# A change to a kernel

A Trainium2 kernel in raw Bass. Each change is traced through the code before it is run; then its result is given, and at the end why.

## The inputs

From the reference program:

~~~python
kernel_name = 'mk_decoder_preln_d1_seqx_r4_4657a9'
~~~

The reference program's inputs, by name, type and shape:

~~~text
x: float32 [8, 256, 512]
ctx_2048: float32 [8, 256, 512]
L0_attn_in_proj_w: float32 [10272, 512]
L0_attn_conv_w: float32 [6144, 1, 4]
L0_attn_conv_b: float32 [6144]
L0_attn_dt_bias: float32 [32]
L0_attn_A_log: float32 [32]
L0_attn_D: float32 [32]
L0_attn_norm_w: float32 [4096]
L0_attn_out_proj_w: float32 [512, 4096]
L0_ffn_gate_up_proj: float32 [4, 512, 1024]
L0_ffn_down_proj: float32 [4, 512, 512]
~~~

## The kernel

This version passes the check below. Parts that the changes do not touch are left out, as marked.

~~~python
from contextlib import ExitStack
import concourse.bass as bass
from concourse import mybir
F32 = mybir.dt.float32
F32R = mybir.dt.float32r
BF16 = mybir.dt.bfloat16
ALU = mybir.AluOpType
ACT = mybir.ActivationFunctionType
AX_X = mybir.AxisListType.X
P = 128
E = 512
KT = E // P
NB, S = 8, 256
TOK = NB * S
# ... lines 15 to 19 left out
G = 8
HPG = H // G
INNER = H * P
# ... lines 23 to 25 left out
CTAPS = 4
CP = CTAPS + 1
XH = 8
XD = S // XH
# ... lines 30 to 34 left out
def after(eng, sem, value):
    if isinstance(value, int) and value <= 0:
        return
    eng.wait_ge(sem, value)
def placed(eng, value):
    return value if isinstance(value, int) else eng.snap(value)
# ... lines 41 to 76 left out
def prepare(nc, sh, half):
    n = f"p{half}_"
    RING = 4
    with ExitStack() as ctx:
        def sb(name, shape, dt):
            return ctx.enter_context(nc.sbuf_tensor(n + name, shape, dt))
# ... lines 83 to 93 left out
        hi_ok, lo_ok = sh.sem(n + "hi_ready"), sh.sem(n + "lo_ready")
        with nc.Block() as block:
# ... lines 96 to 102 left out
            def _(pool):
                for i in range(2):
                    t = slice(i * HT // 2, (i + 1) * HT // 2)
# ... lines 106 to 108 left out
            def _(act):
                for t in range(HT):
                    act.wait_ge(turn_ok, t + 1)
                    act.activation(sh.x_hi[:, :, t * P:(t + 1) * P],
                                   turned[t % RING][:, :].rearrange("p (k c) -> p k c", k=KT),
                                   ACT.Copy).then_inc(hi_ok, 1)
            @block.vector
            def _(dve):
                for i in range(2):
# ... lines 118 to 125 left out
                    t = slice(half_tiles[0], half_tiles[-1] + 1)
                    dve.tensor_scalar(vare[:, t], mv[:, t, 1], LN_EPS, None, ALU.add).then_inc(vare_ok, 1)
                def lo(t):
                    dve.wait_ge(hi_ok, t + 1)
                    dve.tensor_tensor(sh.x_lo[:, :, t * P:(t + 1) * P],
                                      turned[t % RING][:, :].rearrange("p (k c) -> p k c", k=KT),
                                      sh.x_hi[:, :, t * P:(t + 1) * P].bitcast(F32),
                                      ALU.subtract).then_inc(lo_ok, 1)
                for t in range(HT):
                    dve.wait_ge(rstd_ok, 2 * t // HT + 1)
                    after(dve, turn_ok, t - RING + 1)
                    dve.tensor_scalar(xn[:, t % RING, :], x[:, t, :], mv[:, t, 0:1], rstd[:, t:t + 1],
                                      ALU.subtract, ALU.mult).then_inc(xn_ok, 1)
# ... lines 139 to 151 left out
class Finish:
    def __init__(self, nc, sh, ctx, half):
        n = f"f{half}_"
        def sb(name, shape, dt):
            return ctx.enter_context(nc.sbuf_tensor(n + name, shape, dt))
        self.sh, self.rows = sh, slice(half * HALF, (half + 1) * HALF)
# ... lines 158 to 171 left out
    def store_queries(self, sp):
        for i in range(2):
            sp.wait_ge(self.xn_ok, HT // 2 * (i + 1))
            t = slice(HT // 2 * i, HT // 2 * (i + 1))
# ... lines 176 to 192 left out
    def normalise(self, dve):
        dve.wait_ge(self.rstd_ok, 1)
        for t in range(HT):
            dve.tensor_scalar(self.xn[:, t, :], self.sh.acc[:, t, :], self.mv[:, t, 0:1], self.rstd[:, t:t + 1],
                              ALU.subtract, ALU.mult).then_inc(self.xn_ok, 1)
def in_proj(pe, bank, w_hi, w_lo, sh, q):
    t = slice(q * CHUNK, (q + 1) * CHUNK)
    for i, (w, x) in enumerate(((w_hi, sh.x_hi), (w_hi, sh.x_lo), (w_lo, sh.x_hi))):
        for k in range(KT):
            mm = pe.matmul(bank[:, :], w[:, k, :], x[:, k, t], start=(i == 0 and k == 0),
# ... lines 203 to 206 left out
def state_inputs(nc, sh, half):
# ... lines 208 to 210 left out
    with ExitStack() as ctx:
        def sb(name, shape, dt):
            return ctx.enter_context(nc.sbuf_tensor(n + name, shape, dt))
        def ps(name):
            return ctx.enter_context(nc.psum_tensor(n + name, [P, 512], F32))
        raw = sb("raw", [P, 2, 2, KT, P], F32)
# ... lines 217 to 251 left out
        csp_ok, cs_ok = sh.sem(n + "cumsum_ready"), sh.sem(n + "cumsum_copied")
# ... lines 253 to 255 left out
        before = Finish(nc, sh, ctx, half - 1) if half else None
        winv = sh.d_winT.rearrange("(k p) c -> p k c", p=P)
        def col(g, i):
            return 2 * INNER + i * G * P + g * P
        def cpar(g, i):
            return H + i * G + g
        def chunk(c):
            return slice(c % NQ * CHUNK, (c % NQ + 1) * CHUNK)
        def tokens(ap):
            return ap.rearrange("p (t h) -> p t h", h=H)
        with nc.Block() as block:
            @block.sync
            def _(sp):
                def load(g, r):
                    for i in range(2):
                        at = placed(sp, col(g, i))
                        after(sp, w_lo_ok, 2 * (g - 2) + i + 1)
                        sp.dma_start(raw[:, r, i, :, :], winv[:, :, bass.ds(at, P)]).then_inc(w_ld[r][i], 16)
                def store(g):
                    at = placed(sp, g)
                    sp.wait_ge(out_ok, 4 * (g + 1))
                    sp.dma_start(sh.d_cbt[bass.ds(at, 1), :, :].rearrange("g p c -> (g p) c"),
                                 cbt[:, :, :].rearrange("p b c -> p (b c)")).then_inc(cbt_st, 16)
                sp.dma_start(wdt[:, :, :], winv[:, :, 2 * INNER + 2 * G * P:]).then_inc(par_ld, 16)
# ... lines 280 to 290 left out
                sp.dma_start(sh.acc[:, :, :], sh.d_x.rearrange("(n p) e -> p n e", p=P)[
                    :, half * HT:(half + 1) * HT, :]).then_inc(acc_ld, 16)
                store(0)
                with sp.Fori(2, G // 2) as pair:
                    for r in range(2):
                        load(2 * pair + r, r)
                        store(2 * pair + r - 3)
                sp.wait_ge(chain, NCHAIN)
                sp.wait_ge(rows_set, 3)
                sp.dma_start(sh.d_seg[:, :, :], rows[:, :, :]).then_inc(rows_st, 16)
                for g in range(G - 3, G):
                    store(g)
                sp.wait_ge(cbt_st, 16 * G)
                sp.wait_ge(rows_st, 16)
                sp.wait_ge(acc_ld, 16)
            @block.gpsimd
            def _(pool):
                def low(g, r):
                    for i in range(2):
                        pool.wait_ge(w_hi_ok, 2 * g + i + 1)
                        pool.tensor_tensor(w_lo[:, r, i, :, :], raw[:, r, i, :, :],
                                           w_hi[:, r, i, :, :].bitcast(F32), ALU.subtract).then_inc(w_lo_ok, 1)
                pool.memset(tri[:, :, :], 1.0).then_inc(tri_ok, 1)
                low(0, 0)
                if before:
                    before.invert(pool)
                pool.wait_ge(tri_ok, 1)
                pool.affine_select(out=tri[:, 0, :], in_=tri[:, 0, :], compare_op=ALU.is_ge, fill=0.0,
                                   base=0, pattern=[[1, P]], channel_multiplier=-1).then_inc(tri_ok, 1)
                pool.affine_select(out=tri[:, 1, :], in_=tri[:, 1, :], compare_op=ALU.is_gt, fill=0.0,
                                   base=0, pattern=[[-1, P]], channel_multiplier=1).then_inc(tri_ok, 1)
                pool.memset(rows[:, 0:3, SEG_L:], 1.0).then_inc(rows_set, 1)
# ... lines 323 to 333 stand in the diff
                    pool.tensor_copy(rows[:, 3 + r, SEG_X:SEG_W], src[:, HALF:]).then_inc(chain, 1)
                    c += 2
                    pool.wait_ge(chain, c)
                    pool.tensor_tensor(rows[:, 3 + r, SEG_L:SEG_L + HALF], zero[:, :].broadcast_to([H, HALF]),
                                       rows[:, r, SEG_R:SEG_R + HALF], ALU.subtract).then_inc(chain, 1)
                    c += 1
                    if r < 2:
                        pool.tensor_tensor(dst[:, 0:HALF], src[:, 0:HALF], rows[:, r, SEG_R:SEG_R + HALF],
                                           ALU.subtract).then_inc(chain, 1)
                        pool.tensor_tensor(dst[:, HALF:], src[:, HALF:], rows[:, 3 + r, SEG_X:SEG_W],
                                           ALU.subtract).then_inc(chain, 1)
# ... lines 345 to 352 stand in the diff
            def _(pe):
                def products(g, r):
                    pe.wait_ge(bc_ok, NC * (g + 1))
                    for b in range(4):
                        t = b * S
                        pe.matmul(prod[b][:, 0:S], bc[:, r, 0, t:t + P], bc[:, r, 1, t:t + S], start=True, stop=True)
                        pe.matmul(prod[b][:, S:TRI], bc[:, r, 0, t + P:t + S], bc[:, r, 1, t + P:t + S],
                                  start=True, stop=True).then_inc(prod_ok, 1)
                def body(g, r, first=False, beside=lambda c: None):
                    for c in range(NC):
                        i, q = c // NQ, c % NQ
                        if q == 0:
                            pe.wait_ge(w_lo_ok, 2 * g + i + 1)
                        if not first:
                            pe.wait_ge(conv_ok, 3 * (NC * (g - 1) + c + 1))
                        in_proj(pe, pin[c], w_hi[:, r, i, :, :], w_lo[:, r, i, :, :], sh, q).then_inc(in_ok, 1)
                        beside(c)
                        if c == 2 and not first:
                            products(g - 1, 1 - r)
                def steps():
                    pe.wait_ge(wdtl_ok, 1)
                    for q in range(NQ):
                        for i, (w, x) in enumerate(((wdt_hi, sh.x_hi), (wdt_hi, sh.x_lo), (wdt_lo, sh.x_hi))):
                            for k in range(KT):
                                mm = pe.matmul(b_z[q][0:H, :], w[:, k, :], x[:, k, chunk(q)],
                                               start=(i == 0 and k == 0), stop=(i == 2 and k == KT - 1))
                        mm.then_inc(zp_ok, 1)
                def beside_first(c):
                    if c == 1:
                        pe.wait_ge(dt_ok, 1)
                        for t in range(HT):
                            mm = pe.transpose(b_dt[:, t * H:(t + 1) * H], dt[:, t * P:(t + 1) * P],
# ... lines 385 to 398 left out
                def beside_second(c):
                    if c == 2:
                        pe.wait_ge(cs_ok, 3)
# ... lines 402 to 404 left out
                with pe.Fori(1, G // 2) as pair:
                    for r in range(2):
                        body(2 * pair + r, r)
                products(G - 1, 1)
            @block.scalar
            def _(act):
                def split(g, r, i, load):
# ... lines 412 to 414 left out
                    act.activation(w_hi[:, r, i, :, :], raw[:, r, i, :, :], ACT.Copy).then_inc(w_hi_ok, 1)
# ... lines 416 to 419 left out
                def copy(g, b):
                    act.wait_ge(prod_ok, 4 * g + b + 1)
                    after(act, cbt_st, 16 * g)
                    act.activation(cbt[:, b, :], prod[b][:, 0:TRI], ACT.Copy).then_inc(out_ok, 1)
                def body(g, r, load, first=False, last=False):
                    for c in range(NC):
# ... lines 426 to 431 left out
                        act.activation(cb[:, c, :], pin[c][:, :], ACT.Identity,
                                       bias=sh.convp[:, bass.ds(j, 1), CTAPS],
                                       scale=sh.convp[:, bass.ds(j, 1), CTAPS - 1]).then_inc(tap_ok, 1)
                        if c:
                            tanh(g, r, c - 1)
                        elif not first:
# ... lines 438 to 443 left out
                        if c == NC - 1 and first:
                            for b in range(3):
                                act.wait_ge(csp_ok, b + 1)
                                act.activation(cs[:, 512 * b:512 * (b + 1)], b_cs[b][0:H, :], ACT.Copy).then_inc(
                                    cs_ok, 1)
                act.wait_ge(par_ld, 48)
                act.activation(wdt_hi[:, :, :], wdt[:, :, :], ACT.Copy).then_inc(wdt_ok, 1)
# ... lines 451 to 456 left out
                act.activation(az[:, :], az[:, :], ACT.Exp, scale=-1.0).then_inc(sp_ok, 1)
# ... lines 458 to 461 left out
                with act.Fori(1, G // 2 - 1) as pair:
                    body(2 * pair, 0, pair + 1)
                    body(2 * pair + 1, 1, pair + 2)
                body(G - 2, 0, G // 2)
                body(G - 1, 1, None, last=True)
                tanh(G - 1, 1, NC - 1)
                for b in range(4):
                    copy(G - 1, b)
            @block.vector
            def _(dve):
# ... lines 472 to 476 left out
                def body(g, r, first=False):
                    for c in range(NC):
# ... lines 479 to 489 left out
                        elif not first:
# ... lines 491 to 500 left out
                dve.tensor_tensor(wdt_lo[:, :, :], wdt[:, :, :], wdt_hi[:, :, :].bitcast(F32),
                                  ALU.subtract).then_inc(wdtl_ok, 1)
# ... lines 503 to 514 left out
                with dve.Fori(1, G // 2) as pair:
                    for r in range(2):
                        body(2 * pair + r, r)
                gated(G - 1, 1, NC - 1)
def state_space(nc, sh, half):
    n = f"s{half}_"
    NS = NQ * HPG
    NT = CHUNK // P
    NSTR = 3 * HPG
    RING = 4
# ... lines 525 to 531 left out
    SWAP = G // 2
    with ExitStack() as ctx:
        def sb(name, shape, dt):
            return ctx.enter_context(nc.sbuf_tensor(n + name, shape, dt))
        def ps(name):
            return ctx.enter_context(nc.psum_tensor(n + name, [P, 512], F32))
        raw = sb("raw", [P, RING, 512], F32)
# ... lines 539 to 564 left out
        scaled, hi_ok, lo_ok = sem("o_scaled"), sem("whi_ready"), sem("wlo_ready")
# ... lines 566 to 587 left out
        def known(first, s, d):
            return not first or s >= d
# ... lines 590 to 595 left out
        with nc.Block() as block:
            @block.sync
            def _(sp):
                def load(kind, t, g):
                    i = nth(kind, t, g)
                    slot = slot_of(kind, t)
                    at = placed(sp, head(g, t // 2) * P + (INNER if t % 2 == 0 else 0) if kind == "w" else
                                (HPG * g + t) * P * E)
                    if slot % 2 == 0:
                        after(sp, lo_ok, i - RING + 2)
                    if kind == "w":
                        sp.dma_start(raw[:, slot, :].rearrange("p (k c) -> p k c", k=KT),
                                     winv[:, :, bass.ds(at, P)]).then_inc(raw_ld[slot], 16)
                    else:
                        sp.dma_start(raw[:, slot, :], woutv[bass.ds(at, P * E)].rearrange("(p e) -> p e", e=E)).then_inc(
                            raw_ld[slot], 16)
                def load_seg(g, j, first):
                    at = placed(sp, HPG * g + j)
                    if not first:
                        sp.wait_ge(seg_ok, 2 * (NS * g - HPG + j + 1))
                    sp.dma_start(seg[32 * j:32 * j + 6, :],
                                 sh.d_seg[bass.ds(at, 1), :, :].rearrange("h r c -> (h r) c")).then_inc(
# ... lines 618 to 622 left out
                def step(g, s, first=False, last=False, tail=False, swap=False):
                    if tail:
# ... lines 625 to 641 left out
                walk(sp, step, NS, G, 0, swap=SWAP)
            @block.tensor
            def _(pe):
# ... lines 645 to 651 left out
                def project(g, u, s, i):
# ... lines 653 to 658 left out
                    t = slice(i * P, (i + 1) * P)
# ... lines 660 to 664 left out
                def exponents(k, g1, s1, fresh):
                    j, q = s1 % HPG, s1 // HPG
                    r = slice(32 * j, 32 * j + 6)
                    pe.wait_ge(seg_ld[j], 16 * (g1 + 1))
                    for b in range(2):
                        bank = b_seg[b]
# ... lines 671 to 673 left out
                        diag = bank[:, 0:2 * S].rearrange("p (a c) -> p a c", c=S)[:, :, 0:P]
                        pe.matmul(diag, sh.ident_b[:, :], sh.mask[:, :].unsqueeze(1).broadcast_to([P, 2, P]),
                                  start=True, stop=False, skip_group_check=True)
                        pe.matmul(bank[:, 0:P], seg[r, SEG_L + t:SEG_L + t + P], seg[r, t:t + P],
                                  start=False, stop=False, skip_group_check=True)
                        x = SEG_X + t // 2
                        pe.matmul(bank[:, P:S], seg[r, x:x + P], seg[r, t + P:t + S],
                                  start=False, stop=False, skip_group_check=True)
                        pe.matmul(bank[:, S:TRI], seg[r, SEG_L + t + P:SEG_L + t + S], seg[r, t + P:t + S],
                                  start=False, stop=True, skip_group_check=True).then_inc(seg_ok, 1)
                def step(g, s, first=False, last=False, tail=False):
                    k = NS * g + s
                    q = s // HPG
                    prev1 = known(first, s, 1) and not (tail and s >= 1)
                    if not tail:
                        pe.wait_ge(lo_ok, nth("w", 2 * (s % HPG) + 1, g) + 1)
                        if known(first, s, 2):
# ... lines 691 to 695 left out
                    if prev1:
                        g1, s1 = back(g, s, 1, NS)
                        pe.wait_ge(xs_ok, k)
                        if known(first, s, 2):
# ... lines 700 to 706 left out
                    if prev1:
                        if known(first, s, 2):
# ... lines 709 to 713 left out
                    if u is not None:
                        statistics(NS * G if tail else k, u)
                    for u, i in tiles(TILES, g, s, first):
                        project(g, u, s, i)
                    if known(first, s, 2) and not (tail and s >= 2):
# ... lines 719 to 721 left out
                        if known(first, s, 3):
# ... lines 723 to 731 left out
                walk(pe, step, NS, G, HPG + 2)
            @block.scalar
            def _(act):
                def split(kind, t, g, first):
                    i = nth(kind, t, g)
                    slot = slot_of(kind, t)
                    act.wait_ge(raw_ld[slot], 16 * (NSTR // RING * g + nth(kind, t, 0) // RING + 1))
                    if kind == "w":
# ... lines 740 to 742 left out
                        act.activation(w_hi[:, t, :, :], raw[:, slot, :].rearrange("p (k c) -> p k c", k=KT),
                                       ACT.Copy).then_inc(hi_ok, 1)
                    else:
                        if not first:
                            act.wait_ge(out_ok, NT * NQ * g)
                        act.activation(raw[:, slot, :], raw[:, slot, :], ACT.Copy,
                                       scale=sh.normw[:, bass.ds(HPG * g + t, 1)]).then_inc(scaled, 1)
                        act.wait_ge(scaled, HPG * g + t + 1)
                        act.activation(o_hi[:, t, :], raw[:, slot, :], ACT.Copy).then_inc(hi_ok, 1)
                def step(g, s, first=False, last=False, tail=False):
                    k = NS * g + s
                    if not tail:
                        act.wait_ge(hs_ok, k + 1)
                        if known(first, s, 1):
# ... lines 757 to 759 left out
                        act.activation(cb[:, :], b_hs[s % 2][:, :], ACT.Identity,
                                       bias=sh.convp[:, bass.ds(j, 1), CTAPS],
                                       scale=sh.convp[:, bass.ds(j, 1), CTAPS - 1]).then_inc(tap_ok, 1)
                        act.wait_ge(conv_ok, 3 * (k + 1))
                        if known(first, s, 4):
                            act.wait_ge(skip_ok, k - 3)
                        act.activation(xs[:, s % 4, :], cb[:, :], ACT.Tanh).then_inc(tanh_ok, 1)
                    if known(first, s, 1) and not (tail and s >= 1):
                        g1, s1 = back(g, s, 1, NS)
                        act.wait_ge(gate_ok, k)
                        if known(first, s, 3):
                            act.wait_ge(h_ok, k - 2)
                        act.activation(sg[:, s1 % 2, :], b_gate[:, :], ACT.Tanh, scale=0.5).then_inc(gtanh_ok, 1)
                        if known(first, s, 3):
# ... lines 774 to 777 left out
                    if not tail:
                        for kind, t, gg in splits(g, s, last):
                            split(kind, t, gg, first and gg is g)
                    if known(first, s, 2) and not (tail and s >= 2):
# ... lines 782 to 785 left out
                        act.activation(h_hi[:, s2 // HPG, s2 % HPG, :], hf[:, s2 % 2, :], ACT.Copy).then_inc(hhi_ok, 1)
                        if s2 % HPG:
                            if known(first, s, 3):
# ... lines 789 to 792 left out
                walk(act, step, NS, G, 2)
            @block.gpsimd
            def _(pool):
                def split(kind, t, g):
                    i = nth(kind, t, g)
                    pool.wait_ge(hi_ok, i + 1)
                    w, hi = (w_lo[:, t, :, :], w_hi[:, t, :, :]) if kind == "w" else (o_lo[:, t, :], o_hi[:, t, :])
                    src = raw[:, slot_of(kind, t), :]
                    if kind == "w":
                        src = src.rearrange("p (k c) -> p k c", k=KT)
                    pool.tensor_tensor(w, src, hi.bitcast(F32), ALU.subtract).then_inc(lo_ok, 1)
                def step(g, s, first=False, last=False, tail=False):
                    k = NS * g + s
                    if not tail:
# ... lines 807 to 813 left out
                    if known(first, s, 2) and not (tail and s >= 2):
                        g2, s2 = back(g, s, 2, NS)
                        pool.wait_ge(hhi_ok, k - 1)
                        pool.tensor_tensor(h_lo[:, s2 // HPG, s2 % HPG, :], hf[:, s2 % 2, :],
                                           h_hi[:, s2 // HPG, s2 % HPG, :].bitcast(F32), ALU.subtract).then_inc(
                            hlo_ok, 1)
                        u2, j2 = NQ * g2 + s2 // HPG, s2 % HPG
                        if j2 == 0:
                            if known(first, s, 2 + HPG):
# ... lines 823 to 825 left out
                        else:
                            pool.wait_ge(sq_ok, (HPG - 1) * u2 + j2)
                            if known(first, s, 3):
# ... lines 829 to 832 left out
                walk(pool, step, NS, G, 3)
            @block.vector
            def _(dve):
# ... lines 836 to 843 left out
                def step(g, s, first=False, last=False, tail=False, swap=False):
                    k = NS * g + s
                    if not tail:
# ... lines 847 to 855 left out
                    prev1 = known(first, s, 1) and not (tail and s >= 1)
                    if prev1:
# ... lines 858 to 860 left out
                        if known(first, s, 3):
# ... lines 862 to 866 left out
                    if not tail:
# ... lines 868 to 886 left out
                    if known(first, s, 2) and not (tail and s >= 2):
# ... lines 888 to 890 left out
                        if known(first, s, 4):
# ... lines 892 to 904 left out
                walk(dve, step, NS, G, HPG + 2, swap=SWAP)
def walk(eng, step, steps, rounds, tail, swap=None):
    for s in range(steps):
        step(0, s, first=True)
    start = 1
    if swap:
# ... lines 911 to 913 left out
        else:
            with eng.Fori(1, swap) as g:
# ... lines 916 to 920 left out
    if start < rounds - 1:
        with eng.Fori(start, rounds - 1) as g:
# ... lines 923 to 926 left out
    for s in range(tail):
        step(rounds, s, tail=True)
def cross_attention(nc, sh):
    n = "x_"
    NS = 4
    ROUNDS = TOK // P // NS
    HH = P // XD
    NM = KT * HH
    PARTS = 3
    PK = PARTS * XD
    LOW = (2, 1)
    SCALE = float(XD) ** -0.5
    with ExitStack() as ctx:
        def sb(name, shape, dt):
            return ctx.enter_context(nc.sbuf_tensor(n + name, shape, dt))
        sem = lambda name: sh.sem(n + name)
        raw = [sb("raw_q", [PK, HH, E], F32), sb("raw_k", [PK, HH, E], F32)]
        stack = [sb("stack_q", [P, NS, HH, E], F32R), sb("stack_k", [P, NS, HH, E], F32R)]
        vt = sb("vt", [P, 2, KT, P], F32)
        x1 = sb("x1", [P, 2, E], F32)
        pt = sb("pt", [P, KT, HH, E], F32)
        mx = sb("mx", [P, KT, HH], F32)
        mrest = sb("mrest", [P, 2, KT, HH], F32)
        mrow = sb("mrow", [P, KT, P], BF16)
        ssum = sb("ssum", [P, E], F32)
        rsum = sb("rsum", [P, E], F32)
        pv = sb("pv", [P, E], F32)
# ... lines 954 to 957 left out
        b_pv = ctx.enter_context(nc.psum_tensor(n + "b_pv", [P, 512], F32))
        b_sum = ctx.enter_context(nc.psum_tensor(n + "b_sum", [P, 512], F32))
        mrow_set, ones_set = sem("max_rows_cleared"), sem("stack_ones_set")
        raw_ld = [sem("raw_q_loaded"), sem("raw_k_loaded")]
        v_ld = [sem("v_loaded0"), sem("v_loaded1")]
        x1_ld = [sem("x1_loaded0"), sem("x1_loaded1")]
        hi_ok = [sem("q_hi_ready"), sem("k_hi_ready")]
        stack_ok = [sem("q_stack_ready"), sem("k_stack_ready")]
        s_ok, max_ok, part_ok = sem("scores_ready"), sem("maxima_ready"), sem("max_part_chain")
        m_ok, nm_ok = sem("max_turned"), sem("max_rows_ready")
        t_ok, exp_ok, pv_ok = sem("scores_t_ready"), sem("exp_ready"), sem("pv_ready")
        read_ok, recip_ok, scaled_ok, o_ok = sem("values_read"), sem("sums_inverted"), sem("values_scaled"), \
            sem("o_ready")
        o_st = sem("o_stored")
        NREC = 8
        NPART = 5
        src = [sh.d_qn, sh.d_ctx]
        before = Finish(nc, sh, ctx, 1)
        def known(first, s, d):
            return not first or s >= d
        def landed(g, s):
            return 16 * (NS // 2 * g + s // 2 + 1)
        with nc.Block() as block:
            @block.sync
            def _(sp):
                def step(g, s, first=False, last=False, tail=False, swap=False):
                    k = NS * g + s
                    if first and s == 1:
                        before.store_rows(sp)
                        before.store_queries(sp)
                    if swap and s == 0:
                        before.stored(sp)
                    if not tail:
# ... lines 991 to 997 stand in the diff
                    if known(first, s, 3):
                        g3, s3 = back(g, s, 3, NS)
                        to = placed(sp, (NS * g3 + s3) * P)
                        sp.wait_ge(o_ok, k - 2)
                        sp.dma_start(sh.d_x2[bass.ds(to, P), :], o[:, s3 % 2, :]).then_inc(o_st, 16)
                    if known(first, s, 1) and not (tail and s >= 1):
                        g1, s1 = back(g, s, 1, NS)
                        of = placed(sp, (NS * g1 + s1) * P)
                        sp.dma_start(vt[:, s1 % 2, :, :], sh.d_ctxT.rearrange("(i p) t -> p i t", p=P)[
                            :, :, bass.ds(of, P)]).then_inc(v_ld[s1 % 2], 16)
                        sp.dma_start(x1[:, s1 % 2, :], sh.d_x1[bass.ds(of, P), :]).then_inc(x1_ld[s1 % 2], 16)
                walk(sp, step, NS, ROUNDS, 3, swap=HT // NS)
                sp.wait_ge(o_st, 16 * NS * ROUNDS)
            @block.gpsimd
            def _(pool):
                pool.memset(mrow[:, :, :], 0.0).then_inc(mrow_set, 1)
                before.invert(pool)
                pool.wait_ge(before.rstd_ok, 1)
                def scale(g, s, k, first):
                    g3, s3 = back(g, s, 3, NS)
                    p3 = s3 % 2
                    pool.wait_ge(read_ok, 2 * (k - 2))
                    pool.wait_ge(recip_ok, NREC * (k - 2))
                    after(pool, o_st, 16 * (k - 3))
                    pool.tensor_tensor(o[:, p3, :], pv[:, :], rsum[:, :], ALU.mult).then_inc(scaled_ok, 1)
# ... lines 1023 to 1055 stand in the diff
                        pe.wait_ge(max_ok, NM * k)
                    pe.matmul(b_s[m % 3][:, :], stack[0][0:PK, s, i, j * P:(j + 1) * P], stack[1][0:PK, s, i, :],
                              start=True, stop=True).then_inc(s_ok, 1)
                def scores(k, s, first, ps, m):
# ... lines 1060 to 1065 stand in the diff
                              start=True, stop=True).then_inc(t_ok, 1)
                def values(k, g, s, first, ps, i):
                    pe.wait_ge(exp_ok, NM * (k - 1) + HH * (i + 1))
                    if i == 0:
                        g1, s1 = back(g, s, 1, NS)
                        pe.wait_ge(v_ld[s1 % 2], landed(g1, s1))
                        if known(first, s, 2):
                            pe.wait_ge(read_ok, 2 * (k - 1))
                    for h in range(HH):
                        c = slice(XD * h, XD * (h + 1))
                        pe.matmul(b_pv[c, :], vt[:, ps % 2, i, c], pt[:, i, h, :], start=(i == 0),
                                  stop=(i == KT - 1), tile_position=(0, XD * h))
                def sums(i):
                    for h in range(HH):
                        c = slice(XD * h, XD * (h + 1))
                        mm = pe.matmul(b_sum[c, :], sh.onesf[:, :], pt[:, i, h, :], start=(i == 0),
                                       stop=(i == KT - 1), tile_position=(0, XD * h))
                    mm.then_inc(pv_ok, 1)
                def step(g, s, first=False, last=False, tail=False):
# ... lines 1085 to 1095 stand in the diff
                        if old:
                            scores(k, s, first, ps, m)
                            if m % HH == HH - 1 and m > HH:
                                values(k, g, s, first, ps, m // HH - 1)
                            if m % HH == 1 and m > 2 * HH:
                                sums(m // HH - 2)
                    if old:
                        sums(KT - 2)
                    if not tail:
                        pe.wait_ge(part_ok, NPART * (k + 1))
                        if known(first, s, 1):
                            pe.wait_ge(nm_ok, HH * k)
                        for j in range(KT):
                            mm = pe.transpose(b_m[:, j, :], mrow[:, j, :], sh.ident_b[:, :])
                        mm.then_inc(m_ok, 1)
                    if old:
                        values(k, g, s, first, ps, KT - 1)
                        sums(KT - 1)
                walk(pe, step, NS, ROUNDS, 1)
            @block.scalar
            def _(act):
                def high(w, h, k, s, first):
                    if h == 0:
                        act.wait_ge(raw_ld[w], 16 * PARTS * (k + 1))
# ... lines 1120 to 1135 stand in the diff
                        if known(first, s, 1):
                            if known(first, s, 2) and h == 0:
                                act.wait_ge(pv_ok, KT * (k - 2) + i + 1)
# ... lines 1139 to 1146 stand in the diff
                        act.wait_ge(m_ok, k + 1)
                        for h in range(HH):
                            act.activation(stack[0][PK:, s, h, :], b_m[XD * h:XD * (h + 1), :, :].rearrange(
                                "p j c -> p (j c)"), ACT.Copy).then_inc(nm_ok, 1)
                for w in range(2):
                    for h in range(HH):
                        high(w, h, 0, 0, True)
                walk(act, step, NS, ROUNDS, 2)
            @block.vector
            def _(dve):
                def invert(k, piece):
                    if piece == 0:
                        dve.wait_ge(read_ok, 2 * k - 3)
                    c = slice(piece * E // NREC, (piece + 1) * E // NREC)
                    dve.reciprocal(rsum[:, c], ssum[:, c]).then_inc(recip_ok, 1)
                def step(g, s, first=False, last=False, tail=False):
                    k = NS * g + s
                    for m in range(NM):
                        if not tail:
                            i, j = m // KT, m % KT
                            dve.wait_ge(s_ok, NM * k + m + 1)
                            dve.tensor_reduce(mx[:, j, i:i + 1], b_s[m % 3][:, :], AX_X, ALU.max).then_inc(
                                max_ok, 1)
                        if known(first, s, 2) and 1 <= m <= NREC:
                            invert(k, m - 1)
                    if not tail:
                        dve.wait_ge(max_ok, NM * (k + 1))
                        if known(first, s, 1):
                            dve.wait_ge(m_ok, k)
                        part = [mrow[:, :, :].rearrange("p j (h c) -> p j h c", c=XD)[:, :, :, r] for r in range(3)]
                        c = NPART * k
                        dve.tensor_scalar(part[0], mx[:, :, :], -1.0, None, ALU.mult).then_inc(part_ok, 1)
                        dve.wait_ge(part_ok, c + 1)
                        dve.scalar_tensor_tensor(out=mrest[:, 0, :, :], in0=mx[:, :, :], scalar=-1.0, in1=part[0],
                                                 op0=ALU.mult, op1=ALU.subtract).then_inc(part_ok, 1)
                        dve.wait_ge(part_ok, c + 2)
                        dve.tensor_copy(part[1], mrest[:, 0, :, :]).then_inc(part_ok, 1)
                        dve.wait_ge(part_ok, c + 3)
                        dve.tensor_tensor(mrest[:, 1, :, :], mrest[:, 0, :, :], part[1], ALU.subtract).then_inc(
# ... lines 1186 to 1194 stand in the diff
    n = "m_"
    NS = FI // P
    NSTR = 3 * NS
    with ExitStack() as ctx:
        def sb(name, shape, dt):
            return ctx.enter_context(nc.sbuf_tensor(n + name, shape, dt))
        def ps(name):
            return ctx.enter_context(nc.psum_tensor(n + name, [P, 512], F32))
        sem = lambda name: sh.sem(n + name)
        RING = 4
        raw = sb("raw", [P, RING, 512], F32)
        w_hi = sb("w_hi", [P, 2 * NS, KT, P], F32R)
        w_lo = sb("w_lo", [P, 2 * NS, KT, P], F32R)
        d_hi = sb("d_hi", [P, NS, E], F32R)
        d_lo = sb("d_lo", [P, NS, E], F32R)
        x2 = sb("x2", [P, NE * KT, E], F32)
        e_hi = sb("e_hi", [P, 2, KT, CHUNK], F32R)
        e_lo = sb("e_lo", [P, 2, KT, CHUNK], F32R)
        stats = sb("stats", [P, NE * KT, 6], F32)
        mv = sb("mv", [P, NE * KT, 2], F32)
        vare = sb("vare", [P, NE * KT], F32)
        rstd = sb("rstd", [P, NE * KT], F32)
        xn = sb("xn", [P, 2, E], F32)
        tg = sb("tg", [P, CHUNK], F32)
        act_g = sb("act_g", [P, CHUNK], F32)
        mid = sb("mid", [P, 2, CHUNK], F32)
        i_hi = sb("i_hi", [P, 2, NS, CHUNK], F32R)
        i_lo = sb("i_lo", [P, 2, NS, CHUNK], F32R)
        b_g = [ps("b_g0"), ps("b_g1")]
        b_u = [ps("b_u0"), ps("b_u1")]
        b_o = [ps("b_o0"), ps("b_o1")]
        turned = [ps("turned0"), ps("turned1")]
        raw_ld = [sem(f"raw_loaded{i}") for i in range(RING)]
        hi_ok, lo_ok = sem("whi_ready"), sem("wlo_ready")
# ... lines 1229 to 1231 left out
        o_ok, add_ok, st_ok = sem("out_ready"), sem("added"), sem("stored")
# ... lines 1233 to 1239 left out
        with nc.Block() as block:
            @block.sync
            def _(sp):
# ... lines 1243 to 1245 left out
                def tile(g, t):
                    i = NSTR * g + t
                    if not isinstance(g, int) or i >= RING:
                        sp.wait_ge(lo_ok, i - RING + 1)
                    if t < 2 * NS:
                        c = (t // 2) * P + (t % 2) * FI
                        sp.dma_start(raw[:, t % RING, :].rearrange("p (k c) -> p k c", k=KT),
                                     winv[bass.ds(g, 1), :, :, c:c + P].rearrange("e p k c -> (e p) k c")).then_inc(
                            raw_ld[t % RING], 16)
                    else:
                        r = (t - 2 * NS) * P
                        sp.dma_start(raw[:, t % RING, :], sh.d_down[bass.ds(g, 1), r:r + P, :].rearrange(
# ... lines 1258 to 1274 left out
            def _(pe):
# ... lines 1276 to 1282 left out
                def down(g, s):
# ... lines 1284 to 1286 left out
                    for i in range(NS):
                        after(pe, add_ok, NS * g + i - 1)
                        t = slice(i * P, (i + 1) * P)
# ... lines 1290 to 1293 left out
                        mm.then_inc(o_ok, 1)
                def expert(g):
                    pe.wait_ge(elo_ok, KT * (g + 1))
                    for s in range(NS):
                        k = NS * g + s
                        for half, (bank, ok) in enumerate(((b_g, g_ok), (b_u, u_ok))):
# ... lines 1300 to 1302 left out
                            for m, (a, b) in enumerate(((w_hi, e_hi), (w_hi, e_lo), (w_lo, e_hi))):
                                for j in range(KT):
                                    mm = pe.matmul(bank[s % 2][:, :], a[:, w, j, :], b[:, g % 2, j, :],
# ... lines 1306 to 1318 left out
            def _(act):
                def split(g, t):
                    i = NSTR * g + t
                    act.wait_ge(raw_ld[t % RING], 16 * (NSTR // RING * g + t // RING + 1))
                    if t < 2 * NS:
                        if g:
                            act.wait_ge(u_ok if t % 2 else g_ok, NS * (g - 1) + t // 2 + 1)
                        act.activation(w_hi[:, t, :, :], raw[:, t % RING, :].rearrange("p (k c) -> p k c", k=KT),
                                       ACT.Copy).then_inc(hi_ok, 1)
                    else:
                        if g:
                            act.wait_ge(o_ok, NS * g)
                        act.activation(d_hi[:, t - 2 * NS, :], raw[:, t % RING, :], ACT.Copy).then_inc(hi_ok, 1)
                def high(t):
                    act.wait_ge(turn_ok, t + 1)
                    after(act, u_ok, NS * (t // KT - 1))
                    act.activation(parts(e_hi[:, t // KT % 2, :, :], t % KT),
                                   turned[t % 2][:, :].rearrange("p (k c) -> p k c", k=KT), ACT.Copy).then_inc(
# ... lines 1337 to 1343 left out
                for g in range(NE):
                    for s in range(NS):
# ... lines 1346 to 1348 left out
                        act.activation(tg[:, :], b_g[s % 2][:, :], ACT.Tanh, scale=0.5).then_inc(tanh_ok, 1)
# ... lines 1350 to 1353 left out
                        if g >= 2:
                            act.wait_ge(o_ok, NS * (g - 1))
                        act.activation(i_hi[:, g % 2, s, :], mid[:, s % 2, :], ACT.Copy, scale=0.5).then_inc(
# ... lines 1357 to 1367 left out
            def _(pool):
                def invert(e):
                    pool.wait_ge(vare_ok, e + 1)
                    t = slice(e * KT, (e + 1) * KT)
                    pool.tensor_tensor(rstd[:, t], vare[:, t], sh.neghalf[:, 0:KT], ALU.pow).then_inc(rstd_ok, 1)
                invert(0)
                for g in range(NE):
                    for t in range(NSTR):
                        if t == 6 and g + 1 < NE:
                            invert(g + 1)
                        pool.wait_ge(hi_ok, NSTR * g + t + 1)
                        if t < 2 * NS:
                            pool.tensor_tensor(w_lo[:, t, :, :],
                                               raw[:, t % RING, :].rearrange("p (k c) -> p k c", k=KT),
                                               w_hi[:, t, :, :].bitcast(F32), ALU.subtract).then_inc(lo_ok, 1)
                        else:
                            pool.tensor_tensor(d_lo[:, t - 2 * NS, :], raw[:, t % RING, :],
                                               d_hi[:, t - 2 * NS, :].bitcast(F32), ALU.subtract).then_inc(lo_ok, 1)
            @block.vector
            def _(dve):
                def add(g):
                    for i in range(NS):
                        dve.wait_ge(o_ok, NS * g + i + 1)
                        a = x2[:, g * KT + i, :]
                        dve.tensor_tensor(a, b_o[i % 2][:, :], a, ALU.add).then_inc(add_ok, 1)
                def statistics(e):
                    t = slice(e * KT, (e + 1) * KT)
# ... lines 1395 to 1402 left out
                def norm(t):
                    dve.wait_ge(rstd_ok, t // KT + 1)
                    after(dve, turn_ok, t - 1)
                    dve.tensor_scalar(xn[:, t % 2, :], x2[:, t, :], mv[:, t, 0:1], rstd[:, t:t + 1],
                                      ALU.subtract, ALU.mult).then_inc(xn_ok, 1)
                def low(t):
                    dve.wait_ge(ehi_ok, t + 1)
                    dve.tensor_tensor(parts(e_lo[:, t // KT % 2, :, :], t % KT),
                                      turned[t % 2][:, :].rearrange("p (k c) -> p k c", k=KT),
                                      parts(e_hi[:, t // KT % 2, :, :], t % KT).bitcast(F32),
                                      ALU.subtract).then_inc(elo_ok, 1)
                statistics(0)
                norm(0)
                for t in range(1, KT):
                    norm(t)
                    low(t - 1)
                low(KT - 1)
                statistics(1)
                for g in range(NE):
                    for s in range(NS):
# ... lines 1423 to 1427 left out
                        if g + 1 < NE:
                            for i in TURNS.get(s, ()):
                                low((g + 1) * KT + i)
# ... lines 1431 to 1436 left out
                        dve.scalar_tensor_tensor(out=i_lo[:, g % 2, s, :], in0=mid[:, s % 2, :], scalar=0.5,
                                                 in1=i_hi[:, g % 2, s, :].bitcast(F32), op0=ALU.mult,
                                                 op1=ALU.subtract).then_inc(ilo_ok, 1)
# ... lines 1440 to 1447 left out
def program(nc, x, ctx, ctxT, winT, conv, dtb, alog, D, normw, woutT, gu, down, out):
    with ExitStack() as ec:
# ... lines 1450 to 1460 left out
        def keep(stack, name, shape, dt):
            return stack.enter_context(nc.sbuf_tensor(name, shape, dt))
# ... lines 1463 to 1466 left out
        sh.d_cbt = nc.dram_tensor("cbt_rows", (G, P, 4 * TRI), F32, kind="Internal").ap()
# ... lines 1468 to 1473 left out
        sh.onesf = keep(ec, "onesf", [P, XD], F32)
        sh.ones_b = keep(ec, "ones_b", [P, P], BF16)
        sh.neghalf = keep(ec, "neghalf", [P, HT], F32)
        sh.convp = keep(ec, "convp", [P, (INNER + 2 * G * P) // P, CP], F32)
# ... lines 1478 to 1491 left out
def kernel(x, ctx_2048, L0_attn_in_proj_w, L0_attn_conv_w, L0_attn_conv_b, L0_attn_dt_bias, L0_attn_A_log,
# ... lines 1493 to 1500 left out
    groups = [g for first in range(G // HPG) for g in range(first, G, G // HPG)]
    heads = np.array([HPG * g + j for g in groups for j in range(HPG)])
    inner = (heads[:, None] * P + np.arange(P)).reshape(-1)
    conv_rows = np.concatenate([inner, np.arange(INNER, INNER + 2 * G * P)])
    in_rows = np.concatenate([inner, INNER + conv_rows, 2 * INNER + 2 * G * P + heads])
# ... lines 1506 to 1528 left out
~~~

## The check

Each version is built for the chip and then run in the instruction-level simulator with its race detector on. The run must end, and the outputs must be finite and agree with the reference within bounds. A version can fail by a data race, a semaphore race, a deadlock, NaN or inf, wrong values, a read of memory that it has not written, or a refusal by the build. The simulator fills memory that was never written with NaN and refuses most reads of bytes that still belong to an earlier tile.

## Change 1, to the kernel above

~~~diff
--- before.py
+++ after.py
@@ -323,11 +323,12 @@
                 pool.memset(rows[:, 3:6, 0:SEG_L], 1.0).then_inc(rows_set, 1)
                 pool.memset(zero[:, :], 0.0).then_inc(rows_set, 1)
                 low(1, 1)
-                low(2, 0)
                 pool.wait_ge(rows_set, 3)
-                pool.wait_ge(cs_ok, 3)
                 c = 0
                 for r in range(3):
+                    low(2 + r, r % 2)
+                    if r == 0:
+                        pool.wait_ge(cs_ok, 3)
                     src = cs if r % 2 == 0 else rest
                     dst = rest if r % 2 == 0 else cs
                     pool.tensor_copy(rows[:, r, SEG_R:SEG_R + HALF], src[:, 0:HALF]).then_inc(chain, 1)
@@ -345,8 +346,8 @@
                         c += 2
                         pool.wait_ge(chain, c)
                 assert c == NCHAIN
-                low(3, 1)
-                with pool.Fori(2, G // 2) as pair:
+                low(5, 1)
+                with pool.Fori(3, G // 2) as pair:
                     for r in range(2):
                         low(2 * pair + r, r)
             @block.tensor
@@ -991,7 +992,7 @@
                         at = placed(sp, k * P)
                         for w in range(2):
                             if known(first, s, 1):
-                                sp.wait_ge(stack_ok[w], k)
+                                sp.wait_ge(stack_ok[w], HH * k)
                             rows = src[w][bass.ds(at, P), :].rearrange("(h p) e -> p h e", p=XD)
                             for c in range(PARTS):
                                 sp.dma_start(raw[w][XD * c:XD * (c + 1), :, :], rows).then_inc(raw_ld[w], 16)
@@ -1023,33 +1024,37 @@
                     pool.wait_ge(scaled_ok, k - 2)
                     pool.wait_ge(x1_ld[p3], landed(g3, s3))
                     pool.tensor_tensor(o[:, p3, :], o[:, p3, :], x1[:, p3, :], ALU.add).then_inc(o_ok, 1)
+                def low(w, k, s):
+                    at = slice(XD * LOW[w], XD * (LOW[w] + 1))
+                    for h in range(HH):
+                        pool.wait_ge(hi_ok[w], HH * k + h + 1)
+                        st = stack[w][at, s, h, :]
+                        pool.tensor_tensor(st, raw[w][at, h, :], st.bitcast(F32), ALU.subtract).then_inc(
+                            stack_ok[w], 1)
                 def step(g, s, first=False, last=False, tail=False):
                     k = NS * g + s
                     if tail:
-                        pool.wait_ge(stack_ok[1], NS * ROUNDS)
+                        pool.wait_ge(stack_ok[1], HH * NS * ROUNDS)
                         scale(g, s, k, first)
                         return
-                    for w in range(2):
-                        if w and known(first, s, 3):
-                            pool.wait_ge(stack_ok[0], k + 1)
-                            scale(g, s, k, first)
-                            pool.wait_ge(o_ok, k - 2)
-                        pool.wait_ge(hi_ok[w], HH * (k + 1))
-                        if w:
-                            pool.wait_ge(stack_ok[0], k + 1)
-                        elif known(first, s, 1):
-                            pool.wait_ge(stack_ok[1], k)
-                        else:
-                            pool.wait_ge(mrow_set, 1)
-                        low = slice(XD * LOW[w], XD * (LOW[w] + 1))
-                        st = stack[w][low, s, :, :]
-                        pool.tensor_tensor(st, raw[w][low, :, :], st.bitcast(F32), ALU.subtract).then_inc(
-                            stack_ok[w], 1)
+                    if known(first, s, 1):
+                        pool.wait_ge(stack_ok[1], HH * k)
+                    else:
+                        pool.wait_ge(mrow_set, 1)
+                    low(0, k, s)
+                    pool.wait_ge(stack_ok[0], HH * (k + 1))
+                    if known(first, s, 3):
+                        scale(g, s, k, first)
+                        pool.wait_ge(o_ok, k - 2)
+                    low(1, k, s)
                 walk(pool, step, NS, ROUNDS, 3)
             @block.tensor
             def _(pe):
                 def maxima(k, s, first, m):
                     i, j = m // KT, m % KT
+                    if j == 0:
+                        for w in range(2):
+                            pe.wait_ge(stack_ok[w], HH * k + i + 1)
                     if m >= 3:
                         pe.wait_ge(max_ok, NM * k + m - 2)
                     elif m == 0 and known(first, s, 1):
@@ -1060,6 +1065,8 @@
                     i, h = m // HH, m % HH
                     if i == 0:
                         pe.wait_ge(nm_ok, HH * (k - 1) + h + 1)
+                        if h == 0 and isinstance(k, int) and k <= NS:
+                            pe.wait_ge(ones_set, k)
                     if known(first, s, 2) or m >= 2:
                         pe.wait_ge(exp_ok, NM * (k - 1) + m - 1)
                     pe.matmul(b_t[m % 2][:, :], stack[1][:, ps, h, i * P:(i + 1) * P], stack[0][:, ps, h, :],
@@ -1085,11 +1092,6 @@
                     k = NS * g + s
                     old = known(first, s, 1)
                     ps = (s - 1) % NS
-                    if not tail:
-                        for w in range(2):
-                            pe.wait_ge(stack_ok[w], k + 1)
-                        if first and s == 0:
-                            pe.wait_ge(ones_set, 1)
                     for m in range(NM):
                         if not tail:
                             maxima(k, s, first, m)
@@ -1120,16 +1122,17 @@
                         if known(first, s, NS):
                             act.wait_ge(t_ok, NM * (k - NS + 1))
                     act.activation(stack[w][0:PK, s % NS, h, :], raw[w][:, h, :], ACT.Copy).then_inc(hi_ok[w], 1)
-                def readout(k):
+                def readout(k, i):
                     act.wait_ge(pv_ok, KT * (k - 1))
                     if not isinstance(k, int) or k > 2:
                         act.wait_ge(scaled_ok, k - 2)
-                    act.activation(ssum[:, :], b_sum[:, :], ACT.Copy).then_inc(read_ok, 1)
-                    act.activation(pv[:, :], b_pv[:, :], ACT.Copy).then_inc(read_ok, 1)
+                    to, bank = ((ssum, b_sum), (pv, b_pv))[i]
+                    act.activation(to[:, :], bank[:, :], ACT.Copy).then_inc(read_ok, 1)
                 def step(g, s, first=False, last=False, tail=False):
                     k = NS * g + s
                     if tail and s == 1:
-                        readout(k)
+                        readout(k, 0)
+                        readout(k, 1)
                         return
                     for m in range(NM):
                         i, h = m // HH, m % HH
@@ -1139,8 +1142,8 @@
                             act.wait_ge(t_ok, NM * (k - 1) + m + 1)
                             act.activation(pt[:, i, h, :], b_t[m % 2][:, :], ACT.Exp, scale=SCALE).then_inc(
                                 exp_ok, 1)
-                        if m == 0 and known(first, s, 2):
-                            readout(k)
+                        if m in (0, 2) and known(first, s, 2):
+                            readout(k, m // 2)
                         if m % 2 and not tail and not (last and s == NS - 1):
                             high(m // (NM // 2), m // 2 % HH, k + 1, s + 1, first)
                     if not tail:
@@ -1186,9 +1189,10 @@
                             part_ok, 1)
                         dve.wait_ge(part_ok, c + 4)
                         dve.tensor_copy(part[2], mrest[:, 1, :, :]).then_inc(part_ok, 1)
+                        if first:
+                            dve.memset(stack[1][PK:, s, :, :].bitcast(F32), 1.0).then_inc(ones_set, 1)
                 before.statistics(dve)
                 before.normalise(dve)
-                dve.memset(stack[1][PK:, :, :, :].bitcast(F32), 1.0).then_inc(ones_set, 1)
                 dve.wait_ge(mrow_set, 1)
                 walk(dve, step, NS, ROUNDS, 2)
 def experts(nc, sh):
~~~

### Trace

1. Hunks in order.
   - state_inputs, Pool: `low(2,0)`, `low(3,1)` and `low(4,0)` move into the `for r in range(3)` scan. `cs_ok` is waited at r=0. `low(5,1)` follows, then `Fori(3, G // 2)`. It touches `w_lo`, `raw`, `w_hi`, `w_lo_ok` and `chain`.
   - cross_attention, SP: the `raw` reload waits for `HH * k`.
   - Pool: the low parts are done per `h`, so `stack_ok[w]` rises by HH per step.
   - PE `maxima`: waits on `stack_ok` at j==0. `scores`: waits on `ones_set` under a condition. The block at the top of `step` is removed.
   - ACT: `readout` is split over m=0 and m=2.
   - DVE: one ones memset becomes one per `s` in the first round, at the end of the step.

2. state_inputs coverage. G=8. The sequence is 0, 1, then 2, 3, 4 in the scan, then 5, then pair=3 gives 6 and 7. Each g appears once, with slots 0,1,0,1,0,1,0,1, so `w_lo_ok` counts match `2 * g + i + 1`.
   Could the scan deadlock? `low(4,0)` waits for `w_hi_ok` 9 and 10, which need load(4) on SP. Load(4) waits for `w_lo_ok` 5, from `low(2,0)`. Load(5) follows store(1), which needs `out_ok` 8 from ACT copies. SP waits for `chain` only after its loop. In the printed lines neither ACT nor PE waits for `chain`, so no cycle is visible. `low(2,0)` still precedes the `cs_ok` wait, as before. `c` is untouched by `low`, so `NCHAIN` holds.

3. Stack counts. XD=256/8=32, HH=4, KT=4, NM=16, PK=96, NS=4, ROUNDS=2048/128/4=4. For k=0, `low(0,0,0)` brings `stack_ok[0]` to 4 and `low(1,..)` brings `stack_ok[1]` to 4. SP for k=1 waits for `HH * k`=4 on each, so all lows of k=0 have read `raw`. Each low waited for `hi_ok` `HH*k+h+1`, so ACT's reads of `raw` are done too. At the tail, `HH*NS*ROUNDS`=64 is the total.

4. `maxima` reads `stack[0][0:PK, s, i, ...]` and `stack[1][0:PK, s, i, :]`, with i=m//4. The waits at m=0,4,8,12 are for 4k+1 to 4k+4, which is exactly low part h=i. The ACT high part is covered through Pool's `hi_ok` wait. The in-place subtract touches partitions 64:96 for w=0 and 32:64 for w=1, and different `h` are disjoint, so no Pool instruction reads another core's fresh output.
   Can PE starve? At k, Pool's scale needs `recip_ok` 8(k-2), produced by DVE in step k-1 at the latest, so PE step k is not needed. No cycle.

5. `readout`. At k=2, m=0 copies `b_sum` (`read_ok`=1) and m=2 copies `b_pv` (2). DVE's `invert` waits for 2k-3=1, the first copy. PE's first `values` comes at m=7 and waits for `read_ok` 2(k-1)=2. It also needs exps 0 to 3, of which only m=3 follows the second copy on ACT, and that copy needs only `pv_ok` 4(k-1), finished in step k-1. So the bank is not overwritten early, and there is no cycle. `sums` starts at m=9, later still. Pool's scale waits for 2(k-2), consistent with both copies.

6. Ones memset, first trips. DVE step(0,s) issues `dve.memset(stack[1][PK:, s, :, :]...)` after `part[2]`, making `ones_set` s+1. PE `scores` reads `stack[1][:, ps, h, ...]`, all 128 partitions, with ps=(s-1)%4. At k=1 it waits for `ones_set` 1 and reads slot 0; at k=2, 2 and slot 1; at k=3, 3 and slot 2. These close.

7. The fourth slot. Slot 3 is first read at k=4, round g=1, s=0. The wait is guarded by `isinstance(k, int) and k <= NS`. PE is driven by `walk(pe, step, NS, ROUNDS, 1)` with no swap, so start=1, 1 < 3, and the round comes from `eng.Fori(start, rounds - 1) as g`. Is g a Python int there? The file's own `placed` and `after` treat such values as non-int, and other code tests `isinstance(g, int)`. So k = 4*g+0 is a loop value, the test is false, and no `ones_set` 4 is ever waited for by PE.

8. Does another wait cover that memset? Among PE's waits up to `scores(k=4, m=0)`:
   - Step 3's `part_ok` 20 comes from the `part[2]` copy, issued before the memset.
   - `max_ok` NM*k=64 at m=0 comes from reduces of step 3, earlier still.
   - `nm_ok` 13 comes from ACT after `m_ok` 4, from PE transposes that follow `part_ok` 20.
   - `stack_ok` 17 comes from Pool after `hi_ok` and, for w=1, after scale with `recip_ok` 16, from inverts in step 3's m loop, also before the memset.
   - `s_ok` is PE's own, and `exp_ok` NM*3-1 concerns earlier exps.

   None is signalled by the memset or by a later DVE instruction. The first later DVE signal is `max_ok` 65, which PE waits for only in `maxima` at m=3, after scores m=0, 1 and 2 have read slot 3 for h=0, 1 and 2.

9. Could the loops act as a barrier? SP walks with `swap=HT // NS` and splits its rounds differently from PE's walk, so an implicit cross-engine meeting at loop entry would not match. The Trainium skill's architecture overview says engines run in parallel and synchronise only through semaphores. Lines 923 to 926 are left out, but the printed header fixes g as a loop value. The DVE write of partitions 96:128, slot 3, and PE's read of the same bytes are thus unordered.

10. Remaining places. The memset covers partitions 96:128 only, while ACT's highs and Pool's lows stay in 0:96, so there is no overlap. The start at partition 96 is as in the old memset. `first` is a parameter of DVE's step, and later rounds reuse the ones.

11. Weighing. The counts, the split readout and the moved lows hold. The missing order between the slot-3 ones memset and `scores` at k=4 exists on every schedule, and a race detector that follows semaphores should report it even where timing lets the memset finish first. And the likely gap between them is long. The forecast is a data race on `stack[1][96:128, 3]`.

Verdict before the run: it fails with a data race (chance of passing: 8 in 100).

### Result

The version failed with a data race.

~~~text
RaceCondition: Single-core race (core 0)
READ(x_stack_k) without proper synchronization with prior op WRITE(x_stack_k) which is DVE instruction #1805, but this READ is only synchronized with DVE instructions through #1804.
Prior Instruction I-16137 : DVE Memset out=[dt.float32@x_stack_k_set+792576:[[8192, 32], [1, 2048]]] mode=Const constant=1065353216  update:S[x_stack_ones_set]++1
Current Instruction I-13744 :  PE Matmult wait:S[x_exp_ready]>=R[PE_tmp_13741] out=[dt.float32@x_b_t0_set:[[512, 128], [1, 512]]] in=[dt.float32r@x_stack_q_set+6144:[[8192, 128], [1, 512]], dt.float32r@x_stack_k_set+6144:[[8192, 128], [1, 128]]] start_tensor_calc=True stop_tensor_calc=True tile_size=(128, 128) tile_position=(0, 0)  update:S[x_scores_t_ready]++1
~~~

## Trying a fix

Step 7 found it: under the PE's `Fori`, `isinstance(k, int)` is false, so no `ones_set` 4 is awaited. DVE #1805, the memset, starts at 792576 = 96*8192 + 6144, slot 3; the matmul reads `x_stack_k` slot 3, ordered only through #1804. Every `k` needs a wait.

~~~diff
--- before.py
+++ after.py
@@ -1066,6 +1066,6 @@
                     if i == 0:
                         pe.wait_ge(nm_ok, HH * (k - 1) + h + 1)
-                        if h == 0 and isinstance(k, int) and k <= NS:
-                            pe.wait_ge(ones_set, k)
+                        if h == 0:
+                            pe.wait_ge(ones_set, k if first else NS)
                     if known(first, s, 2) or m >= 2:
                         pe.wait_ge(exp_ok, NM * (k - 1) + m - 1)
~~~

The waits are now for 1, 2 and 3 in the first round and 4 in every later step, so slot 3's memset precedes its first read at k=4. DVE raises `ones_set` to 4 in step 3 without needing PE step 4, and it never falls, so repeated waits add no deadlock. The count matches four memsets. The main risk is a second fault, in the moved lows or the split readout, that the first one hid. Chance of passing: 87 in 100.

The patched version passed the check.

The run confirms that the wait for 4 orders slot 3's memset before its first read; the patched version was not run on a chip. It cures the fault and keeps the four split memsets. "Every `k` needs a wait" is false: after the wait at k=4, PE's own order covers later steps, so their repeated waits are redundant. The scan and readout hunks passed alongside it, but no run tested them alone.

## Why change 1 failed

The Trainium skill's architecture page gives the rule: engines synchronise only through semaphores, and unsynchronised access is a real hazard. Before the change, one memset of all four slots preceded DVE's walk, and PE waited for `ones_set` 1 at its first step. A chip run is therefore exposed too: an early read would take unset ones rows. Not run.

The trace in hindsight. One clause is false, without effect on the verdict: step 5 says that the second copy "needs only `pv_ok` 4(k-1)", but for k > 2 `readout` also waits for `scaled_ok` k-2, which Pool's `scale` raises in its own step k. That still makes no cycle, since this `scale` needs only highs, copies and inverts made by step k-1, besides DMA loads and stores. Steps 7 and 8 decided the case, and they hold.

Step 9 leans partly on the left-out body of `walk`; the message settles that no loop meeting orders the pair. Step 11's "the likely gap between them is long" is a guess: no run measures the gap. Step 2 rests partly on left-out waits; the patched version keeps the scan change and passes, which supports it in the simulator.

To carry over. When a one-time fill is split over peeled steps, check the first reader of every slot: where that read falls inside a hardware loop and its count is a loop value, a guard that waits only when the count is a Python int silently drops the wait.
